# Second layer norm of the last token group moved into the previous step of the group pipeline, with its result kept in the first-norm buffer

A Trainium2 kernel in raw Bass, reviewed for correctness before it was run.

## The reference

~~~python
import numpy as np
import jax
import jax.numpy as jnp
def _softmax(x, axis=-1):
    return jax.nn.softmax(x, axis=axis)
def _gelu(x):
    return jax.nn.gelu(x, approximate=True)
def _silu(x):
    return jax.nn.silu(x)
def _sigmoid(x):
    return jax.nn.sigmoid(x)
def _layernorm(x, axis=-1, eps=1e-5):
    m = jnp.mean(x, axis=axis, keepdims=True)
    v = jnp.var(x, axis=axis, keepdims=True)
    return (x - m) / jnp.sqrt(v + eps)
def _scatter_add(tgt, idx, src, axis=0):
    return tgt.at[idx].add(src)
def _segment_sum(src, seg, n):
    return jax.ops.segment_sum(src, seg, n)
kernel_name = 'mk_metaformer_d1_conv_nhwc512_7bcb44'
def setup_inputs(seed: int = 0):
    np.random.seed(seed)
    _w = jnp.asarray
    def _rec_inputs():
        import jax
        import jax.numpy as jnp
        _gk = jax.random.key(seed)
        x = -0.0002023 + 1 * jax.random.normal(jax.random.fold_in(_gk, 1), (64, 14, 14, 512), jnp.float32)
        return x
    x = _rec_inputs()
    def _L0_conv_setup():
        import jax, jax.numpy as jnp
        import numpy as np
        EPS = 1e-06
        NUM_HEADS = 8
        GAMMA = 0.999
        def simple_rms_norm(x):
            return x * jax.lax.rsqrt(jnp.mean(x * x, axis=-1, keepdims=True) + EPS)
        def gtu2d_forward(x, Wu, bu, Wv, bv, Wo, bo, rpe_pos_w, rpe_pos_b, rpe_w1, rpe_b1, rpe_w2, rpe_b2, rpe_w3, rpe_b3, rpe_out_w, rpe_out_b):
            B, n, m, E = x.shape
            d1 = Wu.shape[1]
            hd = d1 // NUM_HEADS
            u = jax.nn.silu(x @ Wu + bu)
            v = jax.nn.silu(x @ Wv + bv)
            v = v.reshape(B, n, m, NUM_HEADS, hd).transpose(0, 3, 1, 2, 4)
            ii = jnp.arange(-(n - 1), n, dtype=jnp.float32)
            jj = jnp.arange(-(m - 1), m, dtype=jnp.float32)
            pos = jnp.stack(jnp.meshgrid(ii, jj, indexing='ij'), axis=-1)
            r = pos @ rpe_pos_w + rpe_pos_b
            for w, b in ((rpe_w1, rpe_b1), (rpe_w2, rpe_b2), (rpe_w3, rpe_b3)):
                r = jax.nn.relu(simple_rms_norm(r)) @ w + b
            r = jax.nn.relu(simple_rms_norm(r)) @ rpe_out_w + rpe_out_b
            a = r.reshape(2 * n - 1, 2 * m - 1, NUM_HEADS, hd).transpose(2, 0, 1, 3)
            dist = jnp.abs(pos[..., 0]) + jnp.abs(pos[..., 1])
            a = a * (GAMMA ** dist)[None, :, :, None]
            t = jnp.zeros((NUM_HEADS, 2 * n, 2 * m, hd), a.dtype)
            t = t.at[:, :n, :m].set(a[:, n - 1:, m - 1:])
            t = t.at[:, n + 1:, :m].set(a[:, :n - 1, m - 1:])
            t = t.at[:, :n, m + 1:].set(a[:, n - 1:, :m - 1])
            t = t.at[:, n + 1:, m + 1:].set(a[:, :n - 1, :m - 1])
            xf = jnp.fft.rfft2(v, s=(2 * n, 2 * m), axes=(2, 3))
            tf = jnp.fft.rfft2(t, s=(2 * n, 2 * m), axes=(1, 2))
            y = jnp.fft.irfft2(xf * tf[None], s=(2 * n, 2 * m), axes=(2, 3))[:, :, :n, :m, :]
            y = y.transpose(0, 2, 3, 1, 4).reshape(B, n, m, d1)
            return u * y @ Wo + bo
        key = jax.random.key(seed)
        ks = jax.random.split(key, 12)
        B, N, M, E = (64, 14, 14, 512)
        D1 = 2 * E
        RPE = 512
        s = 0.02
        inp = {'x': jax.random.normal(ks[0], (B, N, M, E), jnp.float32), 'H': N, 'W': M, 'Wu': jax.random.normal(ks[1], (E, D1), jnp.float32) * s, 'bu': jnp.zeros((D1,), jnp.float32), 'Wv': jax.random.normal(ks[2], (E, D1), jnp.float32) * s, 'bv': jnp.zeros((D1,), jnp.float32), 'Wo': jax.random.normal(ks[3], (D1, E), jnp.float32) * s, 'bo': jnp.zeros((E,), jnp.float32), 'rpe_pos_w': jax.random.normal(ks[4], (2, RPE), jnp.float32) * s, 'rpe_pos_b': jnp.zeros((RPE,), jnp.float32), 'rpe_w1': jax.random.normal(ks[5], (RPE, RPE), jnp.float32) * s, 'rpe_b1': jnp.zeros((RPE,), jnp.float32), 'rpe_w2': jax.random.normal(ks[6], (RPE, RPE), jnp.float32) * s, 'rpe_b2': jnp.zeros((RPE,), jnp.float32), 'rpe_w3': jax.random.normal(ks[7], (RPE, RPE), jnp.float32) * s, 'rpe_b3': jnp.zeros((RPE,), jnp.float32), 'rpe_out_w': jax.random.normal(ks[8], (RPE, D1), jnp.float32) * s, 'rpe_out_b': jnp.zeros((D1,), jnp.float32)}
        return inp
    _L0_conv_all = _L0_conv_setup()
    _L0_conv_in = {k: v for k, v in _L0_conv_all.items() if k in ('Wu', 'bu', 'Wv', 'bv', 'Wo', 'bo', 'rpe_pos_w', 'rpe_pos_b', 'rpe_w1', 'rpe_b1', 'rpe_w2', 'rpe_b2', 'rpe_w3', 'rpe_b3', 'rpe_out_w', 'rpe_out_b', )}
    del _L0_conv_all
    def _L0_ffn_setup():
        import jax, jax.numpy as jnp
        import numpy as np
        def _haar_dwt2(x):
            a = x[:, ::2, ::2]
            b = x[:, ::2, 1::2]
            c = x[:, 1::2, ::2]
            d = x[:, 1::2, 1::2]
            ll = (a + b + c + d) * 0.5
            lh = (a + b - c - d) * 0.5
            hl = (a - b + c - d) * 0.5
            hh = (a - b - c + d) * 0.5
            return (ll, lh, hl, hh)
        def _haar_idwt2(ll, lh, hl, hh):
            a = (ll + lh + hl + hh) * 0.5
            b = (ll + lh - hl - hh) * 0.5
            c = (ll - lh + hl - hh) * 0.5
            d = (ll - lh - hl + hh) * 0.5
            B, H2, W2 = ll.shape
            out = jnp.zeros((B, 2 * H2, 2 * W2), ll.dtype)
            out = out.at[:, ::2, ::2].set(a)
            out = out.at[:, ::2, 1::2].set(b)
            out = out.at[:, 1::2, ::2].set(c)
            out = out.at[:, 1::2, 1::2].set(d)
            return out
        def _interp_linear_last(x, m):
            n = x.shape[-1]
            pos = jnp.linspace(0.0, 1.0, m, dtype=x.dtype) * (n - 1)
            i0 = jnp.clip(jnp.floor(pos).astype(jnp.int32), 0, n - 2)
            w = pos - i0.astype(x.dtype)
            return x[..., i0] * (1.0 - w) + x[..., i0 + 1] * w
        key = jax.random.key(seed)
        k0, k1, k2 = jax.random.split(key, 3)
        b, f, c, hidden = (128, 256, 512, 2048)
        x = jax.random.normal(k0, (b, f, c), dtype=jnp.float32)
        fc1_w = jax.random.normal(k1, (hidden, c), dtype=jnp.float32) * 0.02
        fc1_b = jnp.zeros((hidden,), dtype=jnp.float32)
        fc2_w = jax.random.normal(k2, (c // 2, hidden), dtype=jnp.float32) * 0.02
        fc2_b = jnp.zeros((c // 2,), dtype=jnp.float32)
        return {'x': x, 'fc1_w': fc1_w, 'fc1_b': fc1_b, 'fc2_w': fc2_w, 'fc2_b': fc2_b}
    _L0_ffn_all = _L0_ffn_setup()
    _L0_ffn_in = {k: v for k, v in _L0_ffn_all.items() if k in ('fc1_w', 'fc1_b', 'fc2_w', 'fc2_b', )}
    del _L0_ffn_all
    return {
        "x": x,
        "L0_conv_Wu": _L0_conv_in["Wu"],
        "L0_conv_bu": _L0_conv_in["bu"],
        "L0_conv_Wv": _L0_conv_in["Wv"],
        "L0_conv_bv": _L0_conv_in["bv"],
        "L0_conv_Wo": _L0_conv_in["Wo"],
        "L0_conv_bo": _L0_conv_in["bo"],
        "L0_conv_rpe_pos_w": _L0_conv_in["rpe_pos_w"],
        "L0_conv_rpe_pos_b": _L0_conv_in["rpe_pos_b"],
        "L0_conv_rpe_w1": _L0_conv_in["rpe_w1"],
        "L0_conv_rpe_b1": _L0_conv_in["rpe_b1"],
        "L0_conv_rpe_w2": _L0_conv_in["rpe_w2"],
        "L0_conv_rpe_b2": _L0_conv_in["rpe_b2"],
        "L0_conv_rpe_w3": _L0_conv_in["rpe_w3"],
        "L0_conv_rpe_b3": _L0_conv_in["rpe_b3"],
        "L0_conv_rpe_out_w": _L0_conv_in["rpe_out_w"],
        "L0_conv_rpe_out_b": _L0_conv_in["rpe_out_b"],
        "L0_ffn_fc1_w": _L0_ffn_in["fc1_w"],
        "L0_ffn_fc1_b": _L0_ffn_in["fc1_b"],
        "L0_ffn_fc2_w": _L0_ffn_in["fc2_w"],
        "L0_ffn_fc2_b": _L0_ffn_in["fc2_b"],
    }
def reference(x, L0_conv_Wu, L0_conv_bu, L0_conv_Wv, L0_conv_bv, L0_conv_Wo, L0_conv_bo, L0_conv_rpe_pos_w, L0_conv_rpe_pos_b, L0_conv_rpe_w1, L0_conv_rpe_b1, L0_conv_rpe_w2, L0_conv_rpe_b2, L0_conv_rpe_w3, L0_conv_rpe_b3, L0_conv_rpe_out_w, L0_conv_rpe_out_b, L0_ffn_fc1_w, L0_ffn_fc1_b, L0_ffn_fc2_w, L0_ffn_fc2_b):
    import jax
    import jax.numpy as jnp
    def _L0_conv_ref(x, H, W, Wu, bu, Wv, bv, Wo, bo, rpe_pos_w, rpe_pos_b, rpe_w1, rpe_b1, rpe_w2, rpe_b2, rpe_w3, rpe_b3, rpe_out_w, rpe_out_b):
        import jax, jax.numpy as jnp
        import numpy as np
        EPS = 1e-06
        NUM_HEADS = 8
        GAMMA = 0.999
        def simple_rms_norm(x):
            return x * jax.lax.rsqrt(jnp.mean(x * x, axis=-1, keepdims=True) + EPS)
        def gtu2d_forward(x, Wu, bu, Wv, bv, Wo, bo, rpe_pos_w, rpe_pos_b, rpe_w1, rpe_b1, rpe_w2, rpe_b2, rpe_w3, rpe_b3, rpe_out_w, rpe_out_b):
            B, n, m, E = x.shape
            d1 = Wu.shape[1]
            hd = d1 // NUM_HEADS
            u = jax.nn.silu(x @ Wu + bu)
            v = jax.nn.silu(x @ Wv + bv)
            v = v.reshape(B, n, m, NUM_HEADS, hd).transpose(0, 3, 1, 2, 4)
            ii = jnp.arange(-(n - 1), n, dtype=jnp.float32)
            jj = jnp.arange(-(m - 1), m, dtype=jnp.float32)
            pos = jnp.stack(jnp.meshgrid(ii, jj, indexing='ij'), axis=-1)
            r = pos @ rpe_pos_w + rpe_pos_b
            for w, b in ((rpe_w1, rpe_b1), (rpe_w2, rpe_b2), (rpe_w3, rpe_b3)):
                r = jax.nn.relu(simple_rms_norm(r)) @ w + b
            r = jax.nn.relu(simple_rms_norm(r)) @ rpe_out_w + rpe_out_b
            a = r.reshape(2 * n - 1, 2 * m - 1, NUM_HEADS, hd).transpose(2, 0, 1, 3)
            dist = jnp.abs(pos[..., 0]) + jnp.abs(pos[..., 1])
            a = a * (GAMMA ** dist)[None, :, :, None]
            t = jnp.zeros((NUM_HEADS, 2 * n, 2 * m, hd), a.dtype)
            t = t.at[:, :n, :m].set(a[:, n - 1:, m - 1:])
            t = t.at[:, n + 1:, :m].set(a[:, :n - 1, m - 1:])
            t = t.at[:, :n, m + 1:].set(a[:, n - 1:, :m - 1])
            t = t.at[:, n + 1:, m + 1:].set(a[:, :n - 1, :m - 1])
            xf = jnp.fft.rfft2(v, s=(2 * n, 2 * m), axes=(2, 3))
            tf = jnp.fft.rfft2(t, s=(2 * n, 2 * m), axes=(1, 2))
            y = jnp.fft.irfft2(xf * tf[None], s=(2 * n, 2 * m), axes=(2, 3))[:, :, :n, :m, :]
            y = y.transpose(0, 2, 3, 1, 4).reshape(B, n, m, d1)
            return u * y @ Wo + bo
        return gtu2d_forward(x, Wu, bu, Wv, bv, Wo, bo, rpe_pos_w, rpe_pos_b, rpe_w1, rpe_b1, rpe_w2, rpe_b2, rpe_w3, rpe_b3, rpe_out_w, rpe_out_b)
    def _L0_ffn_ref(x, fc1_w, fc1_b, fc2_w, fc2_b):
        import jax, jax.numpy as jnp
        import numpy as np
        def _haar_dwt2(x):
            a = x[:, ::2, ::2]
            b = x[:, ::2, 1::2]
            c = x[:, 1::2, ::2]
            d = x[:, 1::2, 1::2]
            ll = (a + b + c + d) * 0.5
            lh = (a + b - c - d) * 0.5
            hl = (a - b + c - d) * 0.5
            hh = (a - b - c + d) * 0.5
            return (ll, lh, hl, hh)
        def _haar_idwt2(ll, lh, hl, hh):
            a = (ll + lh + hl + hh) * 0.5
            b = (ll + lh - hl - hh) * 0.5
            c = (ll - lh + hl - hh) * 0.5
            d = (ll - lh - hl + hh) * 0.5
            B, H2, W2 = ll.shape
            out = jnp.zeros((B, 2 * H2, 2 * W2), ll.dtype)
            out = out.at[:, ::2, ::2].set(a)
            out = out.at[:, ::2, 1::2].set(b)
            out = out.at[:, 1::2, ::2].set(c)
            out = out.at[:, 1::2, 1::2].set(d)
            return out
        def _interp_linear_last(x, m):
            n = x.shape[-1]
            pos = jnp.linspace(0.0, 1.0, m, dtype=x.dtype) * (n - 1)
            i0 = jnp.clip(jnp.floor(pos).astype(jnp.int32), 0, n - 2)
            w = pos - i0.astype(x.dtype)
            return x[..., i0] * (1.0 - w) + x[..., i0 + 1] * w
        b, f, c = x.shape
        ll, lh, hl, hh = _haar_dwt2(x)
        ll_up = _interp_linear_last(ll, c)
        h = jax.nn.gelu(jnp.einsum('bfc,hc->bfh', ll_up, fc1_w) + fc1_b, approximate=False)
        ll_new = jnp.einsum('bfh,oh->bfo', h, fc2_w) + fc2_b
        return _haar_idwt2(ll_new, lh, hl, hh)
    def _gn(v, G=32, eps=1e-5):
        B_, H_, W_, C_ = v.shape
        g = v.reshape(B_, H_, W_, G, C_ // G)
        m = jnp.mean(g, axis=(1, 2, 4), keepdims=True)
        s = jnp.var(g, axis=(1, 2, 4), keepdims=True)
        return ((g - m) / jnp.sqrt(s + eps)).reshape(v.shape)
    def _ln_c(v, eps=1e-6):
        m = jnp.mean(v, axis=-1, keepdims=True)
        s = jnp.var(v, axis=-1, keepdims=True)
        return (v - m) / jnp.sqrt(s + eps)
    def _ln_t(v, eps=1e-5):
        m = jnp.mean(v, axis=-1, keepdims=True)
        s = jnp.var(v, axis=-1, keepdims=True)
        return (v - m) / jnp.sqrt(s + eps)
    def _to_tokens(v):
        B_, H_, W_, C_ = v.shape
        return v.reshape(B_, H_ * W_, C_)
    def _from_tokens(t, like):
        return t.reshape(like.shape)
    x = x + _L0_conv_ref(_ln_c(x), 14, 14, L0_conv_Wu, L0_conv_bu, L0_conv_Wv, L0_conv_bv, L0_conv_Wo, L0_conv_bo, L0_conv_rpe_pos_w, L0_conv_rpe_pos_b, L0_conv_rpe_w1, L0_conv_rpe_b1, L0_conv_rpe_w2, L0_conv_rpe_b2, L0_conv_rpe_w3, L0_conv_rpe_b3, L0_conv_rpe_out_w, L0_conv_rpe_out_b)
    t = _to_tokens(x)
    t = t + _L0_ffn_ref(_ln_t(t), L0_ffn_fc1_w, L0_ffn_fc1_b, L0_ffn_fc2_w, L0_ffn_fc2_b)
    x = _from_tokens(t, x)
    return x
_drawn_inputs = setup_inputs
def setup_inputs(seed=0):
    import zlib
    import numpy as np
    out = dict(_drawn_inputs(seed))
    spreads = {'L0_conv_bu': (0.0, 0.1),
     'L0_conv_bv': (0.0, 0.1),
     'L0_conv_bo': (0.0, 0.1),
     'L0_conv_rpe_pos_b': (0.0, 0.1),
     'L0_conv_rpe_b1': (0.0, 0.1),
     'L0_conv_rpe_b2': (0.0, 0.1),
     'L0_conv_rpe_b3': (0.0, 0.1),
     'L0_conv_rpe_out_b': (0.0, 0.1),
     'L0_ffn_fc1_b': (0.0, 0.664),
     'L0_ffn_fc2_b': (0.0, 0.327)}
    factors = {}
    for name, (base, spread) in spreads.items():
        noise = np.random.default_rng([zlib.crc32(name.encode()), seed]).standard_normal(out[name].shape)
        drawn = base * np.exp(spread * noise) if base else spread * noise
        out[name] = jnp.asarray(drawn.astype(out[name].dtype))
    for name, factor in factors.items():
        out[name] = (out[name] * factor).astype(out[name].dtype)
    return out
~~~

## The kernel before

This version passed the check below.

Parts that the change does not touch are left out, as marked.

~~~python
from contextlib import ExitStack
import numpy as np
import concourse.bass as bass
from concourse import mybir
F32 = mybir.dt.float32
F32R = mybir.dt.float32r
U32 = mybir.dt.uint32
ALU = mybir.AluOpType
ACT = mybir.ActivationFunctionType
P = 128
IMAGES, SIDE = 64, 14
POS = SIDE * SIDE
HALF = POS // 2
ROWS_HALF = SIDE // 2
TOKENS = IMAGES * POS
TILES = TOKENS // P
E = 512
EC = E // P
D = 1024
DC = D // P
HID = 2048
HC = HID // P
LL = E // 2
LC = LL // P
REL = 2 * SIDE - 1
NREL = REL * REL
W_REL = -(-NREL // 4) * 4
OT = -(-NREL // P)
CC = 16
CHUNKS = D // CC
VC = P
V_PIECES = 4
FIRST_PIECES = (0, 20, 40, 58, IMAGES)
MORE_PIECES = tuple(range(0, IMAGES + 1, IMAGES // V_PIECES))
TROWS = ROWS_HALF + SIDE
GT = 4
GROUPS = -(-TILES // GT)
# ... lines 38 to 40 left out
def rel_mlp(nc, d, env):
    L = 4
    HW = W_REL // 2
    PIECE = 2048
    W1_BANKS = LC * HID // 512
    with ExitStack() as ctx:
        sb = lambda n, s, t=F32: ctx.enter_context(nc.sbuf_tensor(n, s, t))
        sem = lambda n: ctx.enter_context(nc.semaphore(n))
# ... lines 49 to 55 left out
        H = [[sb(f"mlp_h{p}{i}", [P, EC, OT * P], F32R) for p in ("hi", "lo")] for i in range(2)]
        relu_sq = sb("mlp_relu_sq", [P, 2, 2, W_REL])
        relu, sq = relu_sq[:, 0], relu_sq[:, 1]
        T = sb("mlp_T", [P, OT * P])
        R = sb("mlp_R", [1, W_REL])
# ... lines 61 to 64 left out
        banks = [ctx.enter_context(nc.psum_tensor(f"mlp_ps{i}", [P, 512], F32)) for i in range(8)]
# ... lines 66 to 83 left out
        SPLIT_AT = {(0, 1): 0, (1, 1): 1, (2, 0): 2, (2, 1): 3, (2, 3): 4}
# ... lines 85 to 122 left out
        def _(pe):
            def three(out, a, b, first, last):
                for i, (p, q) in enumerate(((0, 0), (0, 1), (1, 0))):
                    mm = nc.tensor.matmul(out, a[p], b[q], start=(first and i == 0), stop=(last and i == 2))
                return mm
            pe.wait_ge(pos_loaded, 48)
            for l in range(L):
                if l:
                    pe.wait_ge(w_lo, l)
                for m in range(EC):
# ... lines 133 to 138 left out
                    for n in range(2):
                        if l == 0:
                            nc.tensor.matmul(out[n], pos_w[:, c], half(pos, n), start=True, stop=True).then_inc(prod, 1)
                            continue
                        for k in range(EC):
# ... lines 144 to 147 left out
                        if m == 0 and n == 0:
# ... lines 149 to 151 left out
                            for i in range(2):
                                if l > 1:
                                    pe.wait_ge(rooted, 2 * (l - 2) + i + 1)
                                nc.tensor.matmul(banks[6 + i][0:1, 0:HW], ones[:], half(T[:, 0:W_REL], i),
                                                 start=True, stop=True).then_inc(summed, 1)
                    if l:
                        if m == 0:
                            pe.wait_ge(bias_loaded, 16 * (L - 1))
                            pe.wait_ge(rooted, 2 * l)
                        for n in range(2):
                            nc.tensor.matmul(out[n], bias[:, l - 1, c], half(R, n), start=False, stop=True).then_inc(prod, 1)
            pe.wait_ge(w_lo, len(pieces))
            for t in range(OT):
# ... lines 165 to 239 left out
        @block.gpsimd
        def _(pool):
            for n, i in enumerate(SPLIT_AT.values()):
                pool.wait_ge(w_hi, n + 1)
                nc.gpsimd.tensor_tensor(pieces[i][2], stage[i], pieces[i][1].bitcast(F32), ALU.subtract).then_inc(w_lo, 1)
        @block.vector
        def _(dve):
# ... lines 247 to 251 left out
            for l in range(L):
                for m in range(EC):
# ... lines 254 to 262 left out
                    nc.vector.scalar_tensor_tensor(out=T[:, 0:W_REL], in0=T[:, 0:W_REL], scalar=RMS_EPS if m == 0 else 1.0,
                                                   in1=sq[:, use % 2], op0=ALU.mult, op1=ALU.add).then_inc(added, 1)
            dve.wait_ge(col_rooted, 1)
            nc.vector.reciprocal(cinv[:], crms[:]).then_inc(col_inverted, 1)
# ... lines 267 to 270 left out
            for t in range(OT):
                dve.wait_ge(gb_ready, t + 1)
                for n in range(2):
                    dve.wait_ge(a_prod, 2 * t + n + 1)
                    a = env.a_tile[:, t, n * 512:(n + 1) * 512]
                    nc.vector.scalar_tensor_tensor(out=a, in0=banks[2 * (t % 3) + n][:], scalar=coef[:, t:t + 1],
                                                   in1=a, op0=ALU.mult, op1=ALU.add).then_inc(a_ready, 1)
            dve.wait_ge(wv_hi, 1)
            nc.vector.tensor_tensor(env.wv[1][:], env.wv_stage, env.wv[0][:].bitcast(F32), ALU.subtract)
# ... lines 280 to 282 left out
def values(nc, d, env):
    with ExitStack() as ctx:
        sb = lambda n, s, t=F32: ctx.enter_context(nc.sbuf_tensor(n, s, t))
        sem = lambda n: ctx.enter_context(nc.semaphore(n))
# ... lines 287 to 299 left out
        psT = [ctx.enter_context(nc.psum_tensor(f"psTA{i}", [P, E], F32)) for i in range(2)]
        psV = [[ctx.enter_context(nc.psum_tensor(f"psVA{i}{n}", [P, 512], F32)) for n in range(2)] for i in range(2)]
        b_loaded, const_set = sem("bv_loaded"), sem("constA")
        WU_AFTER = 4
        WU_PARTS = EC
# ... lines 305 to 311 left out
        PAIRS = TILES // 2
# ... lines 313 to 324 left out
        def _(sp):
# ... lines 326 to 340 left out
            def first_x():
                sp.wait_ge(wu_lo, WU_PARTS)
                sp.dma_start(in_pairs(env.x, GT), token_pairs(d["x"], 0, GT)).then_inc(env.x_loaded, 16)
            sp.wait_ge(env.a_stored, 16 * OT)
            sp.wait_ge(env.w1_stored, 16 * LC * HID // 512)
# ... lines 346 to 361 left out
        @block.gpsimd
        def _(pool):
            nc.gpsimd.memset(minus_half[:], -0.5).then_inc(const_set, 1)
            pool.wait_ge(const_set, 1)
            def root(j, s, first):
                pool.wait_ge(var_ready, 2 * j + s + 1)
                if not first:
                    pool.wait_ge(normed, 2 * j + s - 1)
                nc.gpsimd.tensor_tensor(rstd[s][:], var[s][:], minus_half[:], ALU.pow).then_inc(rstd_ready, 1)
            first_pair(root)
            done = 1
            for i in range(WU_PARTS):
                upto = before_pair(2 * i // WU_PARTS) + WU_AFTER + 1 + 2 * (i % (WU_PARTS // 2))
                more_pairs(pool, root, done, upto)
                done = upto
                pool.wait_ge(wu_staged, 16 * (2 * i // WU_PARTS + 1))
                k = slice(i * EC // WU_PARTS, (i + 1) * EC // WU_PARTS)
                staged = wu_stage[:, i % (WU_PARTS // 2), :].unsqueeze(1)
                nc.gpsimd.tensor_copy(env.wu[0][:, k, :], staged).then_inc(wu_hi, 1)
                root(upto, 0, False)
                pool.wait_ge(wu_hi, i + 1)
                nc.gpsimd.tensor_tensor(env.wu[1][:, k, :], staged, env.wu[0][:, k, :].bitcast(F32), ALU.subtract).then_inc(wu_lo, 1)
                root(upto, 1, False)
                done = upto + 1
            more_pairs(pool, root, done, PAIRS)
        @block.vector
        def _(dve):
            def norm(j, s, first):
                t = 2 * j + s
                dve.wait_ge(x_loaded[s], 16 * (j + 1) if not first else 16)
                nc.vector.bn_stats(stat[s][:], x[s][:]).then_inc(chain, 1)
                dve.wait_ge(chain, t + 1)
                nc.vector.memset(step_in[:], 0.0)
                nc.vector.bn_aggr(mv[s][:], stat[s][:]).then_inc(mean_ready, 1)
                dve.wait_ge(mean_ready, t + 1)
                nc.vector.tensor_scalar(var[s][:], mv[s][:, 1:2], LN1_EPS, None, ALU.add).then_inc(var_ready, 1)
                dve.wait_ge(rstd_ready, t + 1)
                if not first:
                    dve.wait_ge(turned, t - 1)
                nc.vector.tensor_scalar(xn[s][:], x[s][:], mv[s][:, 0:1], rstd[s][:], ALU.subtract, ALU.mult).then_inc(normed, 1)
            def low(j, s, first):
                t = 2 * j + s
# ... lines 404 to 407 left out
            def bias(j, s, first):
# ... lines 409 to 412 left out
                for n in range(2):
                    c = slice(n * 512, (n + 1) * 512)
                    nc.vector.tensor_tensor(v[s][:, c], psV[s][n][:], bvb[:, c], ALU.add).then_inc(v_pre, 1)
            norm(0, 0, True)
            norm(0, 1, True)
# ... lines 418 to 434 left out
        def _(pe):
            def turn(j, s, first):
# ... lines 437 to 440 left out
                for k in range(EC):
                    mm = nc.tensor.transpose(psT[s][:, k * P:(k + 1) * P], xn[s][:, k * P:(k + 1) * P], ident[:])
                mm.then_inc(turned, 1)
            def project(j, s, first):
                t = 2 * j + s
# ... lines 446 to 468 left out
        def _(act):
            def high(j, s, first):
                t = 2 * j + s
                act.wait_ge(turned, t + 1)
                if not first:
                    act.wait_ge(v_prod, t - 1)
# ... lines 475 to 497 left out
def load_T(sp, nc, env, n, par):
    for p in range(ROWS_HALF):
        src = env.a_rows[bass.ds(n, 1), p]
        sp.dma_start(env.T[par][p * SIDE:(p + 1) * SIDE].rearrange("q (r s) c -> q r (s c)", r=TROWS),
                     src.rearrange("o q r f -> (o q) r f")).then_inc(env.T_loaded[par], 16)
def token_pairs(rows, g, nt):
    return rows[bass.ds(g * GT * P, nt * P), :].rearrange("(t p e) c -> p t (e c)", p=P, e=2)
def in_pairs(t, nt):
    return t[:, 0:nt, :].rearrange("p (t e) c -> p t (e c)", e=2)
def convolve(nc, d, env):
    VCH = D // VC
    TPV = VC // CC
    HQ = CC // 2
    BANKS = HQ // 2
    EARLY = 2
    with ExitStack() as ctx:
        sb = lambda n, s, t=F32: ctx.enter_context(nc.sbuf_tensor(n, s, t))
        sem = lambda n: ctx.enter_context(nc.semaphore(n))
# ... lines 516 to 518 left out
        ps = [ctx.enter_context(nc.psum_tensor(f"psB{i}", [P, 512], F32)) for i in range(2 * BANKS)]
# ... lines 520 to 523 left out
        def _(sp):
            def store_y(n, par):
                for h in range(2):
                    dst = env.y_dram.rearrange("(n h q) (b p) -> n h b q p", h=2, q=HQ, p=POS)[bass.ds(n, 1), h]
                    sp.dma_start(dst.rearrange("o b q p -> (o b) q p"), y[par][h * IMAGES:(h + 1) * IMAGES]).then_inc(y_stored[par], 16)
            def chunk(j, s, tt, first, last):
                n = 2 * TPV * j + TPV * s + tt
                if not (first and n < 2):
# ... lines 532 to 562 left out
        def _(pe):
            def chunk(j, s, tt, first):
# ... lines 565 to 569 left out
                for h in range(2):
                    for qq in range(BANKS):
                        bank = ps[par * BANKS + qq]
                        if h == 0 and not (first and n < 2):
                            pe.wait_ge(out_dve if qq % 2 == 0 else out_act, BANKS // 2 * (n - 2) + qq // 2 + 1)
                        for q in (2 * qq, 2 * qq + 1):
                            for kh in range(2):
# ... lines 577 to 613 left out
def groups(nc, d, env):
    G = GT * P
    GP = G // 2
    YR, HR = 4, 3
    TURN_AT = HC - GT - 1
    with ExitStack() as ctx:
        sb = lambda n, s, t=F32: ctx.enter_context(nc.sbuf_tensor(n, s, t))
        psum = lambda n: ctx.enter_context(nc.psum_tensor(n, [P, 512], F32))
        sem = lambda n: ctx.enter_context(nc.semaphore(n))
# ... lines 623 to 646 left out
        stats1, means1, var1_ready, rstd1_ready = sem("stats1"), sem("means1"), sem("var1_ready"), sem("rstd1_ready")
        stats2, means2, var2_ready, rstd2_ready = sem("stats2"), sem("means2"), sem("var2_ready"), sem("rstd2_ready")
        xn_ready, turned, xth_ready, xtl_ready, bo_added = (sem(n) for n in ("xn_ready", "turned", "xth_ready", "xtl_ready", "bo_added"))
        u_prod, u_ready, z_made, zh_ready, zl_ready, wo_used, acc_ready = (
            sem(n) for n in ("u_prod", "u_ready", "z_made", "zh_ready", "zl_ready", "wo_used", "acc_ready"))
        x1_ready, xn2_ready, s_ready, r_ready = (sem(n) for n in ("x1_ready", "xn2_ready", "s_ready", "r_ready"))
        ll_prod, llh_ready, lll_ready = sem("ll_prod"), sem("llh_ready"), sem("lll_ready")
        h_prod, h_act, hl_ready, h_used = sem("h_prod"), sem("h_act"), sem("hl_ready"), sem("h_used")
        s4_ready, rest_ready, lln_ready, out_ready = sem("s4_ready"), sem("rest_ready"), sem("lln_ready"), sem("out_ready")
        warmed, col_set = sem("warmed"), sem("col_set")
        staged = [sem(f"w_staged{i}") for i in range(2)]
        w_hi, w_lo = sem("w_hi"), sem("w_lo")
        block = ctx.enter_context(nc.Block())
        x_rows = d["x"]
        out_rows = d["out"]
        CONSTS = 4
        pieces = []
# ... lines 664 to 668 left out
        WO = 2
        def stage(i):
            k = pieces[i][0].shape[1]
            return (x1, r)[i % 2].rearrange("p i c -> p (i c)").rearrange("p (k n) -> p k n", k=k)
        def tiles(g):
            return max(0, min(GT, TILES - GT * g)) if g >= 0 else 0
        def halves(g, cur, m):
            return GT // 2 * DC * g + cur // 2 * m
        def iterations(eng, step):
            for g in range(3):
                step(g, tiles(g), tiles(g - 1), tiles(g - 2), tiles(g + 1), g)
            with eng.Fori(3, GROUPS - 2) as g:
                step(g, GT, GT, GT, GT, 3)
            for g in range(GROUPS - 2, GROUPS + 2):
                step(g, tiles(g), tiles(g - 1), tiles(g - 2), tiles(g + 1), 3)
        @block.sync
        def _(sp):
            def load_constants():
                for t, name in ((bu, "bu"), (b1, "b1")):
                    sp.dma_start(t[:], d[name]).then_inc(const_loaded, 16)
                for t, name, n in ((bo, "L0_conv_bo", E), (b2, "L0_ffn_fc2_b", LL)):
                    sp.dma_start(t[:], bass.AP(d[name].tensor, 0, [[0, P], [1, n]])).then_inc(const_loaded, 16)
            def load_x(g, nt):
                sp.dma_start(in_pairs(x, nt), token_pairs(x_rows, g, nt)).then_inc(x_loaded, 16)
            def load_y(g, m, nt):
                sp.dma_start(y[:, m % YR, 0:nt * P], env.y_dram[m * P:(m + 1) * P, bass.ds(g * G, nt * P)]).then_inc(y_loaded[m % YR], 16)
            for i, (src, _, _) in enumerate(pieces):
                if i == WO:
                    load_constants()
                    for m in range(YR):
                        load_y(0, m, GT)
                if i >= 2:
                    sp.wait_ge(w_lo, i - 1)
                sp.dma_start(stage(i), src).then_inc(staged[i % 2], 16)
            def step(g, cur, prev, last, nxt, age):
                if last:
                    sp.wait_ge(out_ready, GT // 2 * (g - 2) + last // 2)
                    sp.dma_start(token_pairs(out_rows, g - 2, last), in_pairs(r, last)).then_inc(out_stored, 16)
                if cur:
                    for m in range(YR, DC):
                        sp.wait_ge(z_made, halves(g, cur, m - YR + 1))
                        load_y(g, m, cur)
                if nxt:
                    sp.wait_ge(bo_added, GT * g + cur)
                    load_x(g + 1, nxt)
                    for m in range(YR):
                        sp.wait_ge(z_made, halves(g, cur, m + YR + 1))
                        load_y(g + 1, m, nxt)
            iterations(sp, step)
            sp.wait_ge(out_stored, 16 * GROUPS)
        @block.gpsimd
        def _(pool):
            nc.gpsimd.memset(minus_half[:], -0.5).then_inc(half_set, 1)
            pool.wait_ge(half_set, 1)
            def first_norm(g, nt):
                pool.wait_ge(var1_ready, g + 1)
                nc.gpsimd.tensor_tensor(rstd1[:, 0:nt], var1[:, 0:nt], minus_half[:, 0:nt], ALU.pow).then_inc(rstd1_ready, 1)
            first_norm(0, GT)
            pool.wait_ge(const_loaded, 16 * CONSTS)
            def step(g, cur, prev, last, nxt, age):
                if prev:
                    pool.wait_ge(var2_ready, g)
                    nc.gpsimd.tensor_tensor(rstd2[:, 0:prev], var2[:, 0:prev], minus_half[:, 0:prev], ALU.pow).then_inc(rstd2_ready, 1)
                for i in range(GT):
                    if i % 2 and i < prev:
                        pool.wait_ge(s_ready, GT * (g - 1) + i + 1)
                        if age >= 2:
                            pool.wait_ge(rest_ready, g - 1)
                        nc.gpsimd.tensor_tensor(s4[:, i // 2, :], s[:, i - 1, :], s[:, i, :], ALU.add).then_inc(s4_ready, 1)
                    if i < cur:
                        if i == 0:
                            pool.wait_ge(xn_ready, GT * g + cur)
                            if age == 0:
                                pool.wait_ge(w_lo, len(pieces) - 1)
                        if prev:
                            pool.wait_ge(r_ready, GT * (g - 1) + i + 1)
                        nc.gpsimd.tensor_tensor(x1[:, i, :], x[:, i, :], bo[:], ALU.add).then_inc(bo_added, 1)
                if nxt:
                    first_norm(g + 1, nxt)
            iterations(pool, step)
        @block.tensor
        def _(pe):
            def turn(g, i, age):
                pe.wait_ge(xn_ready, GT * g + i + 1)
                if age:
                    pe.wait_ge(x1_ready, GT * (g - 1) + i + 1)
                for k in range(EC):
                    mm = nc.tensor.transpose(acc[i][:, k * P:(k + 1) * P], xn[:, i, k * P:(k + 1) * P], ident[:])
                mm.then_inc(turned, 1)
            def three(out, a, b, first, last):
                for i, (p, q) in enumerate(((0, 0), (0, 1), (1, 0))):
                    mm = nc.tensor.matmul(out, a[p], b[q], start=(first and i == 0), stop=(last and i == 2))
                return mm
            def step(g, cur, prev, last, nxt, age):
                n, pairs = cur * P, prev * P // 2
                def make_u(m):
                    if m == 0:
                        pe.wait_ge(xtl_ready, GT * g + cur)
                    if m >= 2:
                        pe.wait_ge(u_ready, DC * g + m - 1)
                    elif age >= 2:
                        pe.wait_ge(h_act, 2 * HC * (g - 1))
                    for k in range(EC):
# ... lines 772 to 775 left out
                def make_ll():
                    pe.wait_ge(s4_ready, GT // 2 * (g - 1) + prev // 2)
                    if age >= 2:
                        pe.wait_ge(lln_ready, g - 1)
                    for t in range(prev // 2):
                        for c in range(LC):
                            mm = nc.tensor.transpose(ffn[1][:, c * GP + t * P:c * GP + (t + 1) * P],
                                                     s4[:, t, c * P:(c + 1) * P], ident[:])
                    mm.then_inc(ll_prod, 1)
                def use_z(q):
                    if age == 0 and q == 0:
                        pe.wait_ge(w_lo, WO)
                    for i in range(cur):
# ... lines 789 to 792 left out
                        if q == DC - 1:
                            mm.then_inc(acc_ready, 1)
                        elif i == cur - 1:
                            mm.then_inc(wo_used, 1)
                def make_h(m):
                    if age == 1 and m == 0:
                        pe.wait_ge(w_lo, len(pieces))
                    if m == 0:
                        pe.wait_ge(lll_ready, g)
                    if m >= 2:
                        pe.wait_ge(h_act, 2 * (HC * (g - 1) + m - 1))
                    elif cur:
                        pe.wait_ge(u_ready, DC * g + DC - 1 + m)
                    else:
# ... lines 807 to 844 left out
        def _(act):
            def high(g, i):
                act.wait_ge(turned, GT * g + i + 1)
                nc.scalar.copy(xth[:, :, i * P:(i + 1) * P], acc[i][:].rearrange("p (k t) -> p k t", k=EC)).then_inc(xth_ready, 1)
            def split_high(i):
# ... lines 850 to 857 left out
            def high_ll(g, pairs):
                act.wait_ge(ll_prod, g)
                nc.scalar.copy(llh[:, :, 0:pairs], ffn[1][:].rearrange("p (c t) -> p c t", c=LC)[:, :, 0:pairs]).then_inc(llh_ready, 1)
            def step(g, cur, prev, last, nxt, age):
                n, pairs = cur * P, prev * P // 2
                if cur:
                    for m in range(DC):
                        act.wait_ge(u_prod, DC * g + m + 1)
                        if age or m >= 2:
                            act.wait_ge(zl_ready, halves(g, cur, m - 1) if m >= 2 else GT // 2 * (DC * g + m - 1))
                        nc.scalar.activation(u[:, m % 2, 0:n], work[m % 2][:, 0:n], ACT.Silu, bias=bu[:, m:m + 1]).then_inc(u_ready, 1)
                        if age == 0 and WO + m < len(pieces):
                            split_high(WO + m)
                        if prev and m == DC - 2:
                            high_ll(g, pairs)
                if prev:
                    if not cur:
                        high_ll(g, pairs)
                    nc.scalar.activation(warm[:, 1:2], half_col[:], ACT.Gelu).then_inc(warmed, 1)
                for m in range(HC):
                    if 0 <= m - TURN_AT < nxt:
                        high(g + 1, m - TURN_AT)
                    if prev:
                        act.wait_ge(h_prod, HC * (g - 1) + m + 1)
                        if age >= 2 or m >= 2:
                            act.wait_ge(hl_ready, HC * (g - 1) + m - 1)
                        if age >= 2 or m >= HR:
                            act.wait_ge(h_used, HC * (g - 1) + m - HR + 1)
                        for dst in (hf[:, m % 2, 0:pairs], hh[:, m % HR, 0:pairs]):
                            nc.scalar.activation(dst, work[m % 2][:, 0:pairs], ACT.Gelu, bias=b1[:, m:m + 1]).then_inc(h_act, 1)
                if nxt:
                    nc.scalar.activation(warm[:, 0:1], half_col[:], ACT.Silu).then_inc(warmed, 1)
            iterations(act, step)
        @block.vector
        def _(dve):
            def statistics(g, lo, hi, src, stat, done):
                for i in range(lo, hi):
                    nc.vector.bn_stats(stat[:, i, :], src[:, i, :]).then_inc(done, 1)
            def variances(g, nt, stat, stats, mv, means, var, eps, done):
                dve.wait_ge(stats, GT * g + nt)
                nc.vector.memset(step_in[:], 0.0)
                for i in range(nt):
                    nc.vector.bn_aggr(mv[:, i, :], stat[:, i, :]).then_inc(means, 1)
                dve.wait_ge(means, GT * g + nt)
                nc.vector.tensor_scalar(var[:, 0:nt], mv[:, 0:nt, 1], eps, None, ALU.add).then_inc(done, 1)
            def norm(i):
                nc.vector.tensor_scalar(xn[:, i, :], x[:, i, :], mv1[:, i, 0:1], rstd1[:, i:i + 1],
                                        ALU.subtract, ALU.mult).then_inc(xn_ready, 1)
            def low(g, i):
                dve.wait_ge(xth_ready, GT * g + i + 1)
                t = slice(i * P, (i + 1) * P)
                nc.vector.tensor_tensor(xtl[:, :, t], acc[i][:].rearrange("p (k t) -> p k t", k=EC),
                                        xth[:, :, t].bitcast(F32), ALU.subtract).then_inc(xtl_ready, 1)
            def second_norm(g, i, age):
                if age >= 2 and i == 0:
                    dve.wait_ge(s4_ready, GT // 2 * g)
                if i == 0:
                    dve.wait_ge(rstd2_ready, g + 1)
                    if age >= 2:
                        dve.wait_ge(out_stored, 16 * g)
                nc.vector.tensor_scalar(r[:, i, :], x1[:, i, :], mv2[:, i, 0:1], rstd2[:, i:i + 1],
                                        ALU.subtract, ALU.mult).then_inc(xn2_ready, 1)
                dve.wait_ge(xn2_ready, GT * g + i + 1)
                even_odd = r[:, i, :].rearrange("p (c e) -> p c e", e=2)
                nc.vector.tensor_tensor(s[:, i, :], even_odd[:, :, 0], even_odd[:, :, 1], ALU.add).then_inc(s_ready, 1)
                dve.wait_ge(s_ready, GT * g + i + 1)
                nc.vector.tensor_tensor(r[:, i, :], r[:, i, :], x1[:, i, :], ALU.add).then_inc(r_ready, 1)
            dve.wait_ge(x_loaded, 16)
            statistics(0, 0, GT, x, stat1, stats1)
            variances(0, GT, stat1, stats1, mv1, means1, var1, LN1_EPS, var1_ready)
            dve.wait_ge(rstd1_ready, 1)
            for i in range(GT):
                norm(i)
            def split_low(i):
                dve.wait_ge(w_hi, i + 1)
                nc.vector.tensor_tensor(pieces[i][2], stage(i), pieces[i][1].bitcast(F32), ALU.subtract).then_inc(w_lo, 1)
            for i in range(GT):
                low(0, i)
            for i in range(WO):
                split_low(i)
            nc.vector.memset(half_col[:], 0.5).then_inc(col_set, 1)
            dve.wait_ge(const_loaded, 16 * CONSTS)
            nc.vector.tensor_scalar(b2[:], b2[:], 0.5, None, ALU.mult).then_inc(b2_halved, 1)
            dve.wait_ge(b2_halved, 1)
            def next_norm(g, nt, stage):
                if stage in (0, 1):
                    if stage == 0:
                        dve.wait_ge(x_loaded, 16 * (g + 1))
                    statistics(g, 2 * stage, min(2 * stage + 2, nt), x, stat1, stats1)
                elif stage == 2:
                    variances(g, nt, stat1, stats1, mv1, means1, var1, LN1_EPS, var1_ready)
                else:
                    if stage == 3:
                        dve.wait_ge(rstd1_ready, g + 1)
                        dve.wait_ge(turned, GT * g)
                    for i in range(2 * (stage - 3), min(2 * (stage - 3) + 2, nt)):
                        norm(i)
            def first_sum(g, i):
                dve.wait_ge(acc_ready, GT * g + i + 1)
                dve.wait_ge(bo_added, GT * g + i + 1)
                nc.vector.tensor_tensor(x1[:, i, :], acc[i][:], x1[:, i, :], ALU.add).then_inc(x1_ready, 1)
            NORM_AT = (4, 5, 6, 8, 9)
            SECOND_NORM_AT = {3: (0, 1), 4: (2,), 5: (3,)}
            FIRST_NORM_AT = {6: (0, 1), 7: (2, 3, 4)}
            def add_sum(g, t):
                blocks = r[:, 2 * t:2 * t + 2, :].rearrange("p e (c w) -> p e c w", w=2)
                add = lln[:, t, :].unsqueeze(1).unsqueeze(3).broadcast_to([P, 2, LL, 2])
                nc.vector.tensor_tensor(blocks, blocks, add, ALU.add).then_inc(out_ready, 1)
            def step(g, cur, prev, last, nxt, age):
                n, pairs = cur * P, prev * P // 2
                for m in range(DC):
                    if m < last // 2:
                        if m == 0:
                            dve.wait_ge(lln_ready, g - 1)
                            dve.wait_ge(r_ready, GT * (g - 2) + last)
                        add_sum(g - 2, m)
                    if cur:
                        dve.wait_ge(u_ready, DC * g + m + 1)
                        dve.wait_ge(y_loaded[m % YR], 16 * (DC // YR * g + m // YR + 1))
                        if m >= 2:
                            dve.wait_ge(wo_used, (DC - 1) * g + m - 1)
                        elif age:
                            dve.wait_ge(acc_ready, GT * g)
                        for t in range(cur // 2):
                            c = slice(2 * t * P, 2 * (t + 1) * P)
                            z = u[:, m % 2, c]
                            nc.vector.tensor_tensor(z.rearrange("c (e p) -> c e p", e=2), z.rearrange("c (e p) -> c e p", e=2),
                                                    y[:, m % YR, c].rearrange("c (p e) -> c e p", e=2), ALU.mult).then_inc(z_made, 1)
                            dve.wait_ge(z_made, halves(g, cur, m) + t + 1)
                            nc.vector.tensor_copy(zh[:, m % 2, c], z).then_inc(zh_ready, 1)
                            dve.wait_ge(zh_ready, halves(g, cur, m) + t + 1)
                            nc.vector.tensor_tensor(zl[:, m % 2, c], z, zh[:, m % 2, c].bitcast(F32), ALU.subtract).then_inc(zl_ready, 1)
                        if age == 0 and WO + m < len(pieces):
                            split_low(WO + m)
                        if age == 0 and m in FIRST_NORM_AT:
                            for stage_of_norm in FIRST_NORM_AT[m]:
                                next_norm(g + 1, nxt, stage_of_norm)
                    if prev:
                        if 0 < m < 3:
                            dve.wait_ge(x1_ready, GT * (g - 1) + prev)
                            statistics(g - 1, 2 * m - 2, min(2 * m, prev), x1, stat2, stats2)
                            if m == 2:
                                variances(g - 1, prev, stat2, stats2, mv2, means2, var2, LN2_EPS, var2_ready)
                        elif m in SECOND_NORM_AT:
                            for i in SECOND_NORM_AT[m]:
                                if i < prev:
                                    second_norm(g - 1, i, age)
                        if m == DC - 2:
                            dve.wait_ge(llh_ready, g)
                            nc.vector.tensor_tensor(lll[:, :, 0:pairs], ffn[1][:].rearrange("p (c t) -> p c t", c=LC)[:, :, 0:pairs],
                                                    llh[:, :, 0:pairs].bitcast(F32), ALU.subtract).then_inc(lll_ready, 1)
                            if last:
                                dve.wait_ge(out_ready, GT // 2 * (g - 1))
                            for t in range(prev // 2):
                                ins = nc.vector.scalar_tensor_tensor(out=lln[:, t, :], in0=s4[:, t, :], scalar=-0.25, in1=b2[:],
                                                                     op0=ALU.mult, op1=ALU.add)
                            ins.then_inc(rest_ready, 1)
                for m in range(HC):
                    if prev:
                        dve.wait_ge(h_act, 2 * (HC * (g - 1) + m + 1))
                        if age >= 2 or m >= HR:
                            dve.wait_ge(h_used, HC * (g - 1) + m - HR + 1)
                        nc.vector.tensor_tensor(hl[:, m % HR, 0:pairs], hf[:, m % 2, 0:pairs], hh[:, m % HR, 0:pairs].bitcast(F32),
                                                ALU.subtract).then_inc(hl_ready, 1)
                    if m < cur:
                        first_sum(g, m)
                    if nxt and age and m in NORM_AT:
                        next_norm(g + 1, nxt, NORM_AT.index(m))
                    if 0 <= m - TURN_AT < nxt:
                        low(g + 1, m - TURN_AT)
                if prev:
                    dve.wait_ge(h_used, HC * g)
                    dve.wait_ge(rest_ready, g)
                    for t in range(prev // 2):
                        ins = nc.vector.scalar_tensor_tensor(out=lln[:, t, :], in0=ffn[t][:, 0:LL], scalar=0.5, in1=lln[:, t, :],
                                                             op0=ALU.mult, op1=ALU.add)
                    ins.then_inc(lln_ready, 1)
            iterations(dve, step)
def metaformer(nc, d):
    env = Env()
    env.a_dram = nc.dram_tensor("rel_kernel", [CHUNKS, NREL, CC], F32).ap()
    env.v_dram = nc.dram_tensor("v_scratch", [TOKENS, D], F32).ap()
    env.y_dram = nc.dram_tensor("y_scratch", [D, TOKENS], F32).ap()
    env.a_rows = bass.AP(env.a_dram.tensor, 0, [[NREL * CC, CHUNKS], [REL * CC, ROWS_HALF], [CC, SIDE], [REL * CC, TROWS], [1, SIDE * CC]])
    env.w1_dram = nc.dram_tensor("w1_scratch", [LL, HID], F32).ap()
    with ExitStack() as ctx:
        sem = lambda n: ctx.enter_context(nc.semaphore(n))
# ... lines 1045 to 1048 left out
        parts = lambda n, s, **side: [ctx.enter_context(nc.sbuf_tensor(f"{n}_{part}", s, F32R, **side)) for part in ("hi", "lo")]
        env.ident = ctx.enter_context(nc.sbuf_tensor("ident", [P, P], F32, side="right"))
        with ExitStack() as first:
            shared = env.shared = first.enter_context(nc.sbuf_tensor("v_chunk0", [P, 2 * IMAGES * VC], F32))
# ... lines 1053 to 1058 left out
            with ExitStack() as second:
                env.wv = [second.enter_context(nc.sbuf_tensor(n, [P, EC, D], F32R)) for n in ("wv_hi", "wv_lo")]
                env.xA = [second.enter_context(nc.sbuf_tensor(f"xA{i}", [P, E], F32)) for i in range(2)]
                rel_mlp(nc, d, env)
                env.x = ctx.enter_context(nc.sbuf_tensor("x", [P, GT, E], F32, side="right"))
                env.wu = parts("wu", [P, EC, D], side="right")
                env.T = [first.enter_context(nc.sbuf_tensor(f"T{i}", [HALF, TROWS * SIDE, CC], F32, side="right")) for i in range(2)]
# ... lines 1066 to 1089 left out
def kernel(**inputs):
# ... lines 1091 to 1101 left out
    d = {n: nc.dram_tensor("in_" + n, a.shape, mybir.dt.from_np(a.dtype), kind="ExternalInput").ap() for n, a in arrays.items()}
    d["out"] = nc.dram_tensor("out", (TOKENS, E), F32, kind="ExternalOutput").ap()
# ... lines 1104 to 1107 left out
~~~

## The change

In the three-stage group pipeline the last, short group had its second norm, pair sums and residual computed in a drain step where most engines have nothing else to do. The change runs that work inside the hidden-layer loop of the step before, in the places where the first norm of a next group would otherwise sit. Because `r` still holds the preceding group's unfinished output, the last group's result goes to `xn`, which is free once its transposes are done. Pool takes the matching root and `sum_four` at the end of that step, and the final add and store pick `r` or `xn` by whether a group lies in between.

~~~diff
--- before.py
+++ after.py
@@ -702,9 +702,10 @@
                 sp.dma_start(stage(i), src).then_inc(staged[i % 2], 16)
             def step(g, cur, prev, last, nxt, age):
                 if last:
                     sp.wait_ge(out_ready, GT // 2 * (g - 2) + last // 2)
-                    sp.dma_start(token_pairs(out_rows, g - 2, last), in_pairs(r, last)).then_inc(out_stored, 16)
+                    result = r if prev else xn
+                    sp.dma_start(token_pairs(out_rows, g - 2, last), in_pairs(result, last)).then_inc(out_stored, 16)
                 if cur:
                     for m in range(YR, DC):
                         sp.wait_ge(z_made, halves(g, cur, m - YR + 1))
                         load_y(g, m, cur)
@@ -722,20 +723,24 @@
             pool.wait_ge(half_set, 1)
             def first_norm(g, nt):
                 pool.wait_ge(var1_ready, g + 1)
                 nc.gpsimd.tensor_tensor(rstd1[:, 0:nt], var1[:, 0:nt], minus_half[:, 0:nt], ALU.pow).then_inc(rstd1_ready, 1)
+            def second_root(g, nt):
+                pool.wait_ge(var2_ready, g + 1)
+                nc.gpsimd.tensor_tensor(rstd2[:, 0:nt], var2[:, 0:nt], minus_half[:, 0:nt], ALU.pow).then_inc(rstd2_ready, 1)
+            def sum_four(g, i, again):
+                pool.wait_ge(s_ready, GT * g + i + 1)
+                if again:
+                    pool.wait_ge(rest_ready, g)
+                nc.gpsimd.tensor_tensor(s4[:, i // 2, :], s[:, i - 1, :], s[:, i, :], ALU.add).then_inc(s4_ready, 1)
             first_norm(0, GT)
             pool.wait_ge(const_loaded, 16 * CONSTS)
             def step(g, cur, prev, last, nxt, age):
-                if prev:
-                    pool.wait_ge(var2_ready, g)
-                    nc.gpsimd.tensor_tensor(rstd2[:, 0:prev], var2[:, 0:prev], minus_half[:, 0:prev], ALU.pow).then_inc(rstd2_ready, 1)
+                if cur and prev:
+                    second_root(g - 1, prev)
                 for i in range(GT):
-                    if i % 2 and i < prev:
-                        pool.wait_ge(s_ready, GT * (g - 1) + i + 1)
-                        if age >= 2:
-                            pool.wait_ge(rest_ready, g - 1)
-                        nc.gpsimd.tensor_tensor(s4[:, i // 2, :], s[:, i - 1, :], s[:, i, :], ALU.add).then_inc(s4_ready, 1)
+                    if cur and i % 2 and i < prev:
+                        sum_four(g - 1, i, age >= 2)
                     if i < cur:
                         if i == 0:
                             pool.wait_ge(xn_ready, GT * g + cur)
                             if age == 0:
@@ -744,8 +749,12 @@
                             pool.wait_ge(r_ready, GT * (g - 1) + i + 1)
                         nc.gpsimd.tensor_tensor(x1[:, i, :], x[:, i, :], bo[:], ALU.add).then_inc(bo_added, 1)
                 if nxt:
                     first_norm(g + 1, nxt)
+                elif cur:
+                    second_root(g, cur)
+                    for i in range(1, cur, 2):
+                        sum_four(g, i, True)
             iterations(pool, step)
         @block.tensor
         def _(pe):
             def turn(g, i, age):
@@ -907,22 +916,24 @@
                 dve.wait_ge(xth_ready, GT * g + i + 1)
                 t = slice(i * P, (i + 1) * P)
                 nc.vector.tensor_tensor(xtl[:, :, t], acc[i][:].rearrange("p (k t) -> p k t", k=EC),
                                         xth[:, :, t].bitcast(F32), ALU.subtract).then_inc(xtl_ready, 1)
-            def second_norm(g, i, age):
-                if age >= 2 and i == 0:
-                    dve.wait_ge(s4_ready, GT // 2 * g)
+            def second_norm(g, i, age, result):
                 if i == 0:
                     dve.wait_ge(rstd2_ready, g + 1)
                     if age >= 2:
-                        dve.wait_ge(out_stored, 16 * g)
-                nc.vector.tensor_scalar(r[:, i, :], x1[:, i, :], mv2[:, i, 0:1], rstd2[:, i:i + 1],
+                        dve.wait_ge(s4_ready, GT // 2 * g)
+                        if result is r:
+                            dve.wait_ge(out_stored, 16 * g)
+                        else:
+                            dve.wait_ge(turned, GT * g + tiles(GROUPS - 1))
+                nc.vector.tensor_scalar(result[:, i, :], x1[:, i, :], mv2[:, i, 0:1], rstd2[:, i:i + 1],
                                         ALU.subtract, ALU.mult).then_inc(xn2_ready, 1)
                 dve.wait_ge(xn2_ready, GT * g + i + 1)
-                even_odd = r[:, i, :].rearrange("p (c e) -> p c e", e=2)
+                even_odd = result[:, i, :].rearrange("p (c e) -> p c e", e=2)
                 nc.vector.tensor_tensor(s[:, i, :], even_odd[:, :, 0], even_odd[:, :, 1], ALU.add).then_inc(s_ready, 1)
                 dve.wait_ge(s_ready, GT * g + i + 1)
-                nc.vector.tensor_tensor(r[:, i, :], r[:, i, :], x1[:, i, :], ALU.add).then_inc(r_ready, 1)
+                nc.vector.tensor_tensor(result[:, i, :], result[:, i, :], x1[:, i, :], ALU.add).then_inc(r_ready, 1)
             dve.wait_ge(x_loaded, 16)
             statistics(0, 0, GT, x, stat1, stats1)
             variances(0, GT, stat1, stats1, mv1, means1, var1, LN1_EPS, var1_ready)
             dve.wait_ge(rstd1_ready, 1)
@@ -958,9 +969,9 @@
                 nc.vector.tensor_tensor(x1[:, i, :], acc[i][:], x1[:, i, :], ALU.add).then_inc(x1_ready, 1)
             NORM_AT = (4, 5, 6, 8, 9)
             SECOND_NORM_AT = {3: (0, 1), 4: (2,), 5: (3,)}
             FIRST_NORM_AT = {6: (0, 1), 7: (2, 3, 4)}
-            def add_sum(g, t):
+            def add_sum(g, t, r):
                 blocks = r[:, 2 * t:2 * t + 2, :].rearrange("p e (c w) -> p e c w", w=2)
                 add = lln[:, t, :].unsqueeze(1).unsqueeze(3).broadcast_to([P, 2, LL, 2])
                 nc.vector.tensor_tensor(blocks, blocks, add, ALU.add).then_inc(out_ready, 1)
             def step(g, cur, prev, last, nxt, age):
@@ -969,9 +980,9 @@
                     if m < last // 2:
                         if m == 0:
                             dve.wait_ge(lln_ready, g - 1)
                             dve.wait_ge(r_ready, GT * (g - 2) + last)
-                        add_sum(g - 2, m)
+                        add_sum(g - 2, m, r if prev else xn)
                     if cur:
                         dve.wait_ge(u_ready, DC * g + m + 1)
                         dve.wait_ge(y_loaded[m % YR], 16 * (DC // YR * g + m // YR + 1))
                         if m >= 2:
@@ -991,18 +1002,19 @@
                             split_low(WO + m)
                         if age == 0 and m in FIRST_NORM_AT:
                             for stage_of_norm in FIRST_NORM_AT[m]:
                                 next_norm(g + 1, nxt, stage_of_norm)
-                    if prev:
+                    if prev and cur:
                         if 0 < m < 3:
                             dve.wait_ge(x1_ready, GT * (g - 1) + prev)
                             statistics(g - 1, 2 * m - 2, min(2 * m, prev), x1, stat2, stats2)
                             if m == 2:
                                 variances(g - 1, prev, stat2, stats2, mv2, means2, var2, LN2_EPS, var2_ready)
                         elif m in SECOND_NORM_AT:
                             for i in SECOND_NORM_AT[m]:
                                 if i < prev:
-                                    second_norm(g - 1, i, age)
+                                    second_norm(g - 1, i, age, r)
+                    if prev:
                         if m == DC - 2:
                             dve.wait_ge(llh_ready, g)
                             nc.vector.tensor_tensor(lll[:, :, 0:pairs], ffn[1][:].rearrange("p (c t) -> p c t", c=LC)[:, :, 0:pairs],
                                                     llh[:, :, 0:pairs].bitcast(F32), ALU.subtract).then_inc(lll_ready, 1)
@@ -1022,8 +1034,16 @@
                     if m < cur:
                         first_sum(g, m)
                     if nxt and age and m in NORM_AT:
                         next_norm(g + 1, nxt, NORM_AT.index(m))
+                    if cur and not nxt:
+                        if m == NORM_AT[0]:
+                            dve.wait_ge(x1_ready, GT * g + cur)
+                            statistics(g, 0, cur, x1, stat2, stats2)
+                        elif m == NORM_AT[1]:
+                            variances(g, cur, stat2, stats2, mv2, means2, var2, LN2_EPS, var2_ready)
+                        elif 0 <= m - NORM_AT[2] < cur:
+                            second_norm(g, m - NORM_AT[2], age, xn)
                     if 0 <= m - TURN_AT < nxt:
                         low(g + 1, m - TURN_AT)
                 if prev:
                     dve.wait_ge(h_used, HC * g)
~~~

## The check

The check is the build for the chip, then a run in the instruction-level simulator with its race detector on. The run must end, and the outputs must be finite and agree with the reference within bounds. The ways it can end:

A. it passes
B. a data race: two accesses to the same memory (SBUF, PSUM or DRAM) that nothing orders, a PSUM bank conflict among them
C. a semaphore race: a wait that different increments can meet, or an increment or clear that is not ordered with a wait and can change what the wait sees
D. deadlock or hang: instructions wait on each other for ever, whether the build finds the cycle, the simulator stops, or the run times out
E. NaN or inf turns up in an output or on the way
F. wrong values: finite, but they differ from the reference by more than the check allows
G. a read of memory that was never written or still holds another tile's data, or an access out of bounds
H. the build refuses the kernel: no space, an operand or instruction that the hardware rules do not allow, or a check of the builder such as low-precision accumulation
I. the chip stops the program with an error

## The review, before the run

Sizes: `TILES` = 98, `GT` = 4, `GROUPS` = 25, so group 24 has 2 tiles. The tail steps as (cur, prev, last, nxt) are g=23 (4,4,4,2), g=24 (2,4,4,0), g=25 (0,2,4,0) and g=26 (0,0,2,0). Only g=24 meets `cur and not nxt`, and only g=25 loses its old second norm. Group 24 is therefore normalised exactly once on both DVE and Pool.

**Choice of buffer.** Group 23 is written to `r` in step 24, then added and stored in step 25, where prev=2 selects `r`. Group 24 is added and stored in step 26, where prev=0 selects `xn`. SP and DVE use the same test, and steps 2 to 24 all have prev nonzero.

**`xn` reuse (least trusted place).** PE's `turn(24, i)` reads `xn` in step 23. The new wait is `turned` ≥ 4·24+2 = 98, the total over all tiles. The increment sits on the last of four transposes; PE matmuls complete in order, as the Trainium skill's "TensorE: Matmul & The Clock Gate" states. No `next_norm` follows, so nothing overwrites `xn` before the store. Its indexing matches `r`, and the fp32 `ident` transposes imply fp32. The declaration is not shown, which leaves a small risk.

**`s` and `s4`.** DVE waits for `s4_ready` ≥ 48 (24 groups of two), so Pool has finished reading group 23's `s`. Pool's `sum_four(24, 1, True)` waits for `s_ready` ≥ 98 and `rest_ready` ≥ 24. That 24th increment follows `llh_ready` 24, hence `ll_prod` 24, so PE's transposes and DVE's own reads of the old `s4` are over. In step 25 `make_ll` wants 48+1 = 49, which this sum supplies.

**Statistics.** `x1_ready` 98 precedes `statistics`. `stats2` and `means2` both reach 98. `mv2` and `rstd2` are overwritten only after `second_norm(23)` waited on `xn2_ready` 96. `var2` is rewritten after `rstd2_ready` 24 was seen. Pool then waits for `var2_ready` 25 and gives `rstd2_ready` 25.

**Deadlock.** In step 24 Pool finishes both sums of group 23 and both `x1` tiles before it blocks on `var2_ready` 25. PE's `make_ll` for group 23 therefore has `s4_ready` 48. DVE increments `rest_ready` in the `DC` loop, before the hidden loop, so Pool's later wait can end. DVE computes the variances at m=5 and waits for the root at m=6. No cycle forms.

**Order lost in step 25.** `make_ll` no longer trails DVE's step-25 work. It still waits for `lln_ready` 24 before it rewrites `ffn[1]`. `lln` is rewritten only after `out_ready` 48. `llh` and `lll` are rewritten only behind `ll_prod` 25, which comes after PE's reads of the previous group.

**Stores.** The stores of groups 23 and 24 may now be in flight together on `out_stored`. The skill's "DMA: Bandwidth & Descriptors" warns that mixed completions can meet an intermediate wait. The last intermediate wait is 16·23 in step 24, before the group 23 store can be issued (`out_ready` 48 comes in step 25). The final wait is 16·25, the full total. For `xn`, SP waits for `out_ready` 49, which is `add_sum(24, 0, xn)`.

**Steady loop.** `second_root(g - 1, prev)` and `sum_four(g - 1, ...)` reproduce the old wait values. `result is r` is a build-time identity test, so the `turned` branch is never emitted with a symbolic g. Swapping the `s4_ready` and `rstd2_ready` waits changes no dependency.

**Numerics and space.** The operations and their order per tile are unchanged, and nothing new is allocated.

Chances: A 93%, B 2%, C 1%, D 1%, E 0.3%, F 1%, G 0.7%, H 0.7%, I 0.3%.

Forecast: A

## The result

The version passed the check.

## Which parts matter

Each of these was run through the same check:

- the change without its part at lines 706 to 706 (from `sp.dma_start(token_pairs(out_rows, g - 2, last), in_pairs(r, last)).th`) of the kernel before: gave wrong values ("output 0 (64, 14, 14, 512): relative error 1.978e-01 (under 2e-2 is asked for); farthest at (63, 6, 2, 311): 7.708880424499512 for -5.899964809417725")

## Why

The change holds because group 24 is computed once, kept in one buffer from norm to store, and every buffer it reuses has been released first. With 98 tiles in groups of four, group 24 has two tiles. The tail steps as (cur, prev, last, nxt) are 24: (2, 4, 4, 0), 25: (0, 2, 4, 0) and 26: (0, 0, 2, 0).

**Which buffer holds the result.** In step 24 `second_norm(g, m - NORM_AT[2], age, xn)` runs at m = 6 and 7 and leaves norm plus residual in `xn`. Meanwhile `r` holds group 23, which gets its final add and its store in step 25. `add_sum(g - 2, m, r if prev else xn)` and `result = r if prev else xn` use the same test. In step 25 prev is 2, so both pick `r`; in step 26 prev is 0, so both pick `xn`.

The run with one part left out decides that the store half matters. With the store fixed to `r`, it gave wrong values with relative error 1.978e-01, farthest at (63, 6, 2, 311). That token is 63·196 + 6·14 + 2 = 12434, and group 24 starts at token 24·512 = 12288. By the code, `r` then holds group 23's finished rows, so finite but wrong rows go out. The stale group covers 256 of 12544 tokens. If the error is a norm ratio and the rows are unrelated, about √(2·256/12544) ≈ 0.20 is expected, which fits; the metric itself is not shown.

**Reuse of `xn`.** PE reads `xn` in the transposes of `turn`. DVE waits with `dve.wait_ge(turned, GT * g + tiles(GROUPS - 1))`, which is 98, the whole count. DVE had also passed `low(24, 1)` in step 23, which waits for `xth_ready` 98, and ACT raises that only after `turned` 98. The explicit wait therefore appears to be implied already; a run without it was not made.

**Reuse of `s` and `s4`.** DVE waits for `s4_ready` 48 before it rewrites `s`. Pool waits for `s_ready` 98 and, through `again`, for `rest_ready` 24 before it rewrites `s4`. DVE's increment to 24 comes after its `llh_ready` 24 wait, which follows PE's transposes of the old `s4`, and after DVE's own reads of it. The `s_ready` 98 increment also comes later than all of these in DVE's program, so the `rest_ready` wait may be implied too; a run without it was not made.

**Counts.** `var2_ready` and `rstd2_ready` reach 25, `s_ready` and `r_ready` reach 98, and `s4_ready` reaches 49. In step 25 PE's `make_ll` asks for 48 + 1 = 49. In step 26 the add asks for `r_ready` 98 and the store for `out_ready` 48 + 1 = 49.

**Progress in step 24.** Pool issues group 23's two sums and group 24's two `x1` adds first, and only then `second_root(g, cur)`, which waits for `var2_ready` 25. DVE issues `variances` at m = 5 of the hidden loop and waits for the root at m = 6. Pool's later `rest_ready` wait is met by an increment that DVE issues in its earlier `DC` loop. No circle forms.

**Stores.** The old wait on `out_stored` before group 24's norm is gone, so the last two stores may overlap. They read different buffers, and the only wait shown after both is the full `16 * GROUPS`.

The evidence does not test the other guards singly, nor show what time the move saves.

## On a chip

No chip run is shown, so the time saved stays open. On ordering, the last two stores can now share `out_stored` in flight; the Trainium skill's "DMA: Bandwidth & Descriptors" says that only the full increment means the data has landed, and the printed code's only wait after both is for the full `16 * GROUPS`.

## The review in hindsight

The forecast of a pass was right. The step that decided it was the buffer choice: "SP and DVE use the same test", worked out for steps 25 and 26. The left-out run confirms that the store's half of this choice carries the result, since a store fixed to `r` puts wrong values into group 24's tokens; the add's half was not run.

No step of the review turned out wrong. The review named the reuse of `xn` as the place deserving least trust and closed it soundly with the `turned` wait; it did not mention a second order that is also there. The line `dve.wait_ge(xth_ready, GT * g + i + 1)` in `low`, passed by DVE in step 23, already follows `turned` 98 through ACT, so that place appears to be guarded twice. In the one run with a part left out, the store's choice of buffer was the place where a slip showed in the output.

## What to carry to other kernels

When a change moves a pipeline's last trip into another buffer, list every later toucher of the result, the in-place add and the outgoing store included, and evaluate each one's buffer choice in every tail step with real numbers. A consumer left on the old buffer can read complete, finite data of the previous group; here the run with the old store ended in wrong values, not in a reported race. Where a wait that kept DMAs apart disappears, check that every remaining wait on the shared semaphore that can run while both are in flight asks for the full total.
